# A change to a kernel

A Trainium2 kernel in raw Bass. Each change is traced through the code before it is run; then its result is given, and at the end why.

## The inputs

From the reference program:

~~~python
kernel_name = 'mk_adaln_ffn_d1_seqx_r4_c89a0a'
_drawn_inputs = setup_inputs
def setup_inputs(seed: int=0):
    np.random.seed(seed)
    _w = jnp.asarray
    def _rec_inputs():
        import jax
        import jax.numpy as jnp
        _rk = jax.random.key(seed)
        x = 7.22e-05 + 1 * jax.random.normal(jax.random.fold_in(_rk, 1), (16, 256, 512), jnp.float32)
        _lenS = 256 - jax.random.randint(jax.random.fold_in(_rk, 7), (16,), 0, max(1, 256 // 4) + 1, jnp.int32)
        _lenS2 = 256 - jax.random.randint(jax.random.fold_in(_rk, 8), (16,), 0, max(1, 256 // 4) + 1, jnp.int32)
        cond_2048 = jax.random.bernoulli(jax.random.fold_in(_rk, 11), 0.5063, (16, 512)).astype(jnp.float32)
        return (x, cond_2048)
    x, cond_2048 = _rec_inputs()
    def _L0_cond_setup():
        import jax, jax.numpy as jnp
        import numpy as np
        NH = 8
        NEG = -1e+30
        key = jax.random.key(seed)
        k1, k2, k3, k4 = jax.random.split(key, 4)
        B, D, T = (4, 256, 512)
        x = jax.random.normal(k1, (B, D, T), dtype=jnp.float32)
        mask = jax.random.randint(k2, (B, T), 0, 2).astype(jnp.float32)
        lim = float(np.sqrt(6.0 / (D + D)))
        Wq = jax.random.uniform(k3, (D, D), dtype=jnp.float32, minval=-lim, maxval=lim)
        Wo = jax.random.uniform(k4, (D, D), dtype=jnp.float32, minval=-lim, maxval=lim)
        return {'x': x, 'mask': mask, 'Wq': Wq, 'Wo': Wo}
    _L0_cond_all = _L0_cond_setup()
    _L0_cond_in = {k: v for k, v in _L0_cond_all.items() if k in ('Wq', 'Wo')}
    del _L0_cond_all
    def _L0_ffn_setup():
        import jax, jax.numpy as jnp
        import numpy as np
        B, S, D, I, E, K = (4, 256, 512, 256, 8, 2)
        key = jax.random.key(seed)
        ks = jax.random.split(key, 7)
        def w(k, shape, fan_in):
            return jax.random.normal(k, shape, dtype=jnp.float32) * fan_in ** (-0.5)
        return {'hidden_states': jax.random.normal(ks[0], (B, S, D), dtype=jnp.float32), 'router_w': w(ks[1], (D, E), D), 'gate_up_w': w(ks[2], (E, D, 2 * I), D), 'down_w': w(ks[3], (E, I, D), I), 'shared_gate_w': w(ks[4], (D, I), D), 'shared_up_w': w(ks[5], (D, I), D), 'shared_down_w': w(ks[6], (I, D), I)}
    _L0_ffn_all = _L0_ffn_setup()
    _L0_ffn_in = {k: v for k, v in _L0_ffn_all.items() if k in ('router_w', 'gate_up_w', 'down_w', 'shared_gate_w', 'shared_up_w', 'shared_down_w')}
    del _L0_ffn_all
    return {'x': x, 'cond_2048': cond_2048, 'L0_cond_Wq': _L0_cond_in['Wq'], 'L0_cond_Wo': _L0_cond_in['Wo'], 'L0_ffn_router_w': _L0_ffn_in['router_w'], 'L0_ffn_gate_up_w': _L0_ffn_in['gate_up_w'], 'L0_ffn_down_w': _L0_ffn_in['down_w'], 'L0_ffn_shared_gate_w': _L0_ffn_in['shared_gate_w'], 'L0_ffn_shared_up_w': _L0_ffn_in['shared_up_w'], 'L0_ffn_shared_down_w': _L0_ffn_in['shared_down_w']}
def setup_inputs(seed=0):
    import zlib
    import numpy as np
    out = dict(_drawn_inputs(seed))
    spreads = {}
    factors = {}
    for name, (base, spread) in spreads.items():
        noise = np.random.default_rng([zlib.crc32(name.encode()), seed]).standard_normal(out[name].shape)
        drawn = base * np.exp(spread * noise) if base else spread * noise
        out[name] = jnp.asarray(drawn.astype(out[name].dtype))
    for name, factor in factors.items():
        out[name] = (out[name] * factor).astype(out[name].dtype)
    return out
~~~

## The kernel

This version passes the check below. Parts that the changes do not touch are left out, as marked.

~~~python
from contextlib import ExitStack
import numpy as np
import concourse.bass as bass
from concourse import mybir
ALU = mybir.AluOpType
ACT = mybir.ActivationFunctionType
AX = mybir.AxisListType
F32 = mybir.dt.float32
F32R = mybir.dt.float32r
I32 = mybir.dt.int32
P = 128
BANK = 512
DK = 32
# ... lines 14 to 22 stand in the diff
BANK_OF = dict([(m[0], m[-1]) for m in MISC + MISC_SETUP + MISC_TAIL])
def misc_list(kind):
    return [m for m in MISC
            if not (kind == FIRST and m[0].startswith("prev"))
            and not (kind == PENULT and m[0] == "proj0")
            and not (kind == LAST and m[0] in ("proj0", "proj1", "v0", "max0"))]
def in_bank(uses, name):
    return [m[0] for m in uses if m[-1] == BANK_OF[name]]
def misc_count(b, kind, name):
    before = len(in_bank(MISC_SETUP, name))
    if kind != FIRST:
        middles = b - 2 if kind == LAST else b - 1
        before = before + len(in_bank(misc_list(FIRST), name)) + len(in_bank(misc_list(MIDDLE), name)) * middles
    if kind == LAST:
        before = before + len(in_bank(misc_list(PENULT), name))
    return before + in_bank(misc_list(kind), name).index(name)
def setup_count(name):
    return in_bank(MISC_SETUP, name).index(name)
# ... lines 41 to 44 left out
def build(nc, x, cond, wq, wo, router_w, gate_up_w, down_w, sh_gate_w, sh_up_w, sh_down_w, out):
    B, D, T = x.shape
    E, _, F2 = gate_up_w.shape
    I = F2 // 2
    KD = D // P
    KT = T // P
    NQ = T // P
    G = D // P
    TOKENS = B * D
    TT = TOKENS // P
# ... lines 55 to 57 left out
    with ctx:
        def sb(name, shape, dt=F32):
            return ctx.enter_context(nc.sbuf_tensor(name, shape, dt))
        def sem(name):
            return ctx.enter_context(nc.semaphore(name))
        bank = [ctx.enter_context(nc.psum_tensor(f"bank{i}", [P, BANK], F32)) for i in range(8)]
# ... lines 64 to 68 left out
        shared_loaded = sem("shared_loaded")
        attention = ExitStack()
        ctx.enter_context(attention)
        def sb(name, shape, dt=F32):
            return attention.enter_context(nc.sbuf_tensor(name, shape, dt))
        HPU = 4
        NJ = HPU * NQ
# ... lines 76 to 78 left out
        R_MASK, R_MAX = 3 * DK, 3 * DK + 1
        K_LOGIT, K_ALL = 3 * DK, R_MAX + 2
        STACK_LOADS, MASK_LOADS, MAX_LOADS, SPLIT_STORES = 16 * 6, 16 * 2, 16 * 2, 16 * 2
        ADDS = 6
        logit_bank, key_bank, ctx_bank, misc = bank[0:2], bank[2:4], bank[4:6], bank[6:8]
        w_nat = sb("w_nat", [P, 2, KD, D])
# ... lines 85 to 94 stand in the diff
        qm = sb("qm", [P, T])
        q_hi = [sb(f"q_hi{g}", [P, T], F32R) for g in range(G)]
        q_lo = [sb(f"q_lo{g}", [P, T], F32R) for g in range(G)]
        q_stack = [[sb(f"q_stack{par}_{g}", [P, HPU, T], F32R) for g in range(G)] for par in range(2)]
        k_stack = [[sb(f"k_stack{par}_{g}", [P, HPU, T], F32R) for g in range(G)] for par in range(2)]
# ... lines 100 to 104 left out
        probsT = sb("probsT", [P, NJ, T])
        key_sum = [sb(f"key_sum{g}", [P, HPU, T]) for g in range(G)]
        sums_turned = sb("sums_turned", [P, T // DK, DK])
        inv_sum = sb("inv_sum", [P, T // DK])
        inv_wide = sb("inv_wide", [P, T])
# ... lines 110 to 122 stand in the diff
        max_loaded = [[sem(f"max_loaded{par}_{g}") for g in range(G)] for par in range(2)]
        ident_cleared = sem("ident_cleared")
        ident_ready = sem("ident_ready")
        ones_ready = sem("ones_ready")
        written = [sem(f"misc_written{i}") for i in range(2)]
        emptied = [sem(f"misc_emptied{i}") for i in range(2)]
        qm_ready = sem("qm_ready")
        hi_ready = sem("hi_ready")
        lo_ready = sem("lo_ready")
        logits_written = sem("logits_written")
        logits_reduced = sem("logits_reduced")
        max_hi_ready = sem("max_hi_ready")
        keys_written = sem("keys_written")
        probs_ready = sem("probs_ready")
        weighed = sem("weighed")
        added = sem("added")
        inv_chain = sem("inv_chain")
        normalised = sem("normalised")
        hidden_stored = sem("hidden_stored")
        pool_waits_passed = sem("pool_waits_passed")
        sp_waits_passed = sem("sp_waits_passed")
# ... lines 144 to 152 left out
        def is_int(n, m):
            return isinstance(n, int) and n == m
        def exists(kind, g, du):
            return not (kind == PENULT and g + du > 3) and not (kind == LAST and g + du > 1)
        def place(b, par, g, du):
            db, gg = divmod(g + du, G)
            return b + db, (par + db) % 2, gg
        def nth(b, par, each):
            return (b - par) // 2 * each + each if isinstance(b, int) else each // 2 * b + (each - each // 2 * par)
        def tail(name):
# ... lines 163 to 179 stand in the diff
                    b2, par2, _ = place(b, par, g, -2)
                    sp.wait_ge(stack_loaded[par2][g], nth(b2, par2, STACK_LOADS))
                    passed()
                ready, src, dst = ((hi_ready, q_hi, hi_dram), (lo_ready, q_lo, lo_dram))[part]
                sp.wait_ge(ready, u + 1)
                passed()
                sp.dma_start(dst[g, :, :, :].rearrange("h d t -> (h d) t"), src[g][:, :].bitcast(F32))\
                    .then_inc(split_stored, 16)
            def load_stacks(b, par, g):
                u = 2 * b + g
                if not (isinstance(u, int) and u < 4):
                    sp.wait_ge(keys_written, NJ * (u - 3))
# ... lines 192 to 202 stand in the diff
                                 mask_dram[i, bass.ds(b, 1), :].unsqueeze(1).broadcast_to([1, HPU, T]))\
                        .then_inc(mask_row_loaded[par][g], 16)
            def load_max(par, g, name, count):
                sp.wait_ge(emptied[BANK_OF[name]], count + 1)
                passed()
                for i, part in enumerate((max_hi, max_lo)):
                    dst = q_stack[par][g][R_MAX + i:R_MAX + i + 1, :, :]
                    sp.dma_start(dst.bitcast(F32).rearrange("o h (q p) -> o (h q) p", p=P), part[:, :].bitcast(F32))\
                        .then_inc(max_loaded[par][g], 16)
            def store_hidden(b, copied):
                for i in range(2):
                    sp.wait_ge(emptied[i], copied[i])
                    passed()
# ... lines 216 to 236 stand in the diff
            load_mask_row(0, 0, 1)
            store_split(1, 1, 0, 0)
            store_split(1, 1, 0, 1)
            load_max(0, 0, "first_max0", setup_count("first_max0"))
            for dst, src in zip(shared_in, (sh_gate_w, sh_up_w)):
                sp.dma_start(dst[:, :, :], src.rearrange("(k p) i -> p k i", p=P)).then_inc(shared_loaded, 16)
# ... lines 243 to 260 stand in the diff
            sp.wait_ge(hidden_stored, 16 * B + 16)
        @block.gpsimd
        def _(pool):
            def passed():
                pool.sem_inc(pool_waits_passed, 1)
            nc.gpsimd.memset(ident[:, :], 0.0).then_inc(ident_cleared, 1)
            pool.wait_ge(ident_cleared, 1)
            nc.gpsimd.affine_select(out=ident[:, :], in_=ident[:, :], compare_op=ALU.not_equal, fill=1.0,
                                    base=0, pattern=[[-1, P]], channel_multiplier=1).then_inc(ident_ready, 1)
            pool.wait_ge(mask_loaded, 16)
            nc.gpsimd.tensor_scalar(mask_k[:, :], mask_rows[:, :], MASK_NEG, -MASK_NEG, ALU.mult, ALU.add)\
                .then_inc(mask_split, 1)
            def lower(b, g):
# ... lines 274 to 280 stand in the diff
                    .then_inc(lo_ready, 1)
            def add_probs(b, g, k, pair):
                u = 2 * b + g
                pool.wait_ge(probs_ready, NJ * u + HPU * k + 2 * pair + 2)
# ... lines 285 to 288 left out
                if k == 1:
                    if not (isinstance(u, int) and u < 2):
                        pool.wait_ge(normalised, u - 1)
# ... lines 292 to 295 left out
                    passed()
                    nc.gpsimd.tensor_tensor(total, total, probs(k), ALU.add).then_inc(added, 1)
            for u in range(3):
                lower(*divmod(u, G))
# ... lines 300 to 306 stand in the diff
                            add_probs(b, g, k, pair)
            rows(pool, body)
        @block.tensor
# ... lines 310 to 374 stand in the diff
                        j = (route, [done("prev_hidT0"), done("prev_hidT1")])
                    elif name.startswith("prev_hidT"):
# ... lines 377 to 387 stand in the diff
                nc.tensor.matmul(logit_bank[i % 2][:, :], q_stack[par][g][0:K_LOGIT, h, q * P:(q + 1) * P],
                                 k_stack[par][g][0:K_LOGIT, h, :], start=True, stop=True).then_inc(logits_written, 1)
            def find_keys(b, par, g, j):
                n = NJ * (2 * b + g) + j
                k, h = divmod(j, HPU)
                if j == 0:
                    pe.wait_ge(mask_row_loaded[par][g], nth(b, par, MASK_LOADS))
                    pe.wait_ge(max_loaded[par][g], nth(b, par, MAX_LOADS))
                if not (isinstance(n, int) and n < 2):
                    pe.wait_ge(probs_ready, n - 1)
                nc.tensor.matmul(key_bank[j % 2][:, :], k_stack[par][g][0:K_ALL, h, k * P:(k + 1) * P],
                                 q_stack[par][g][0:K_ALL, h, :], start=True, stop=True).then_inc(keys_written, 1)
            def weigh(b, g, k):
                u = 2 * b + g
                pe.wait_ge(probs_ready, NJ * u + HPU * (k + 1))
                if k == 0 and not (isinstance(u, int) and u < 2):
                    pe.wait_ge(normalised, u - 1)
                for h in range(HPU):
                    last = nc.tensor.matmul(ctx_bank[g][h * DK:(h + 1) * DK, :], vals[g][:, k, h, :],
                                            probsT[:, HPU * k + h, :], start=(k == 0), stop=(k == NQ - 1))
                last.then_inc(weighed, 1)
# ... lines 409 to 419 stand in the diff
            pe.wait_ge(ones_ready, 5)
            for i in range(LEAD):
                find_logits(0, 0, 1, i)
            pe.wait_ge(router_loaded, 16)
            def body(b, kind, par):
                for s in range(2 * NJ):
                    g, j = divmod(s, NJ)
                    du, i = divmod(j + LEAD, NJ)
# ... lines 428 to 434 stand in the diff
                        elif g == 1:
                            weigh(b, 0, NQ - 1)
                        elif kind != FIRST:
                            weigh(b - 1, 1, NQ - 1)
# ... lines 439 to 447 left out
        def _(act):
            def empty(name, count, dst, view=lambda m: m[:, :]):
                i = BANK_OF[name]
                act.wait_ge(written[i], count + 1)
                nc.scalar.activation(dst, view(misc[i]), ACT.Copy).then_inc(emptied[i], 1)
            def upper(b, g, name, count):
# ... lines 454 to 460 stand in the diff
                i = BANK_OF[name]
                act.wait_ge(written[i], count + 1)
                if not is_int(2 * b + g, 0):
                    b1, par1, g1 = place(b, par, g, -1)
                    act.wait_ge(max_loaded[par1][g1], nth(b1, par1, MAX_LOADS))
                nc.scalar.activation(max_hi[:, :], misc[i][0:NJ, 0:P], ACT.Copy, scale=-1.0).then_inc(max_hi_ready, 1)
            def empty_values(b, g, name, count):
                u = 2 * b + g
                if not (isinstance(u, int) and u < 2):
                    act.wait_ge(weighed, NQ * (u - 1))
                empty(name, count, vals[g][:, :, :, :], lambda m: m[:, :].rearrange("p (k h d) -> p k h d", k=NQ, h=HPU))
            def exp(b, g, j):
                u = 2 * b + g
                k, h = divmod(j, HPU)
                act.wait_ge(keys_written, NJ * u + j + 1)
                if not is_int(u, 0):
                    if h == 0:
                        act.wait_ge(weighed, NQ * (u - 1) + k + 1)
                    if h % 2 == 0:
                        act.wait_ge(added, ADDS * (u - 1) + 2 * max(k - 1, 0) + h // 2 + 1)
# ... lines 481 to 487 stand in the diff
                        upper(b + 1, 1, name, c)
                    elif name == "proj0":
                        upper(b + 2, 0, name, c)
                    elif name == "v1":
# ... lines 492 to 500 left out
                    elif name.startswith("prev_hid"):
                        act.wait_ge(hidden_stored, 16 * b)
                        empty(name, c, hid[:, int(name[-1]), :])
            def weights(name, dst):
                empty(name, setup_count(name), dst, lambda m: m[:, :].rearrange("p (k c) -> p k c", k=KD))
            weights("wqT", wqT[:, :, :])
            upper(0, 0, "p0", setup_count("p0"))
# ... lines 508 to 513 stand in the diff
                for s in range(2 * NJ):
                    g, j = divmod(s, NJ)
                    exp(b, g, j)
                    empty_misc(b, kind, par, s)
            rows(act, body)
            act.wait_ge(hidden_stored, 16 * B)
# ... lines 520 to 524 left out
        def _(dve):
# ... lines 526 to 529 left out
                    .then_inc(logits_reduced, 1)
            def lower_max(b, g, name, count):
                i = BANK_OF[name]
                dve.wait_ge(max_hi_ready, 2 * b + g + 1)
# ... lines 534 to 547 stand in the diff
                nc.vector.transpose(sums_turned[:, :, :].rearrange("p c r -> p (c r)"), misc[i][:, :])\
                    .then_inc(emptied[i], 1)
            def invert(name, count, u):
                dve.wait_ge(emptied[BANK_OF[name]], count + 1)
                nc.vector.reciprocal(inv_sum[:, :], sums_turned[:, :, 0]).then_inc(inv_chain, 1)
                dve.wait_ge(inv_chain, 2 * u + 1)
                nc.vector.transpose(inv_wide[:, :], inv_sum[:, :].unsqueeze(2).broadcast_to([P, T // DK, DK]))\
                    .then_inc(inv_chain, 1)
            def normalise(b, g):
                u = 2 * b + g
# ... lines 558 to 585 stand in the diff
                                          misc[i][:, 0:KD * E].rearrange("p (k e) -> p k e", k=KD)).then_inc(emptied[i], 1)
            nc.vector.memset(ones_col[:, :], 1.0).then_inc(ones_ready, 1)
# ... lines 588 to 596 stand in the diff
            for i in range(LEAD):
                reduce(0, 1, i)
            def body(b, kind, par):
                for s in range(2 * NJ):
                    g, j = divmod(s, NJ)
                    du, i = divmod(j + LEAD, NJ)
# ... lines 603 to 609 stand in the diff
            dve.wait_ge(written[BANK_OF["prev_hid1"]], misc_count(B - 1, LAST, "prev_hid1") + 1)
            normalise(B - 1, 1)
            i = BANK_OF["tail_router"]
            dve.wait_ge(written[i], tail("tail_router") + 1)
            nc.vector.tensor_copy(logits_all[:, (B - 1) * KD:B * KD, :],
                                  misc[i][:, 0:KD * E].rearrange("p (k e) -> p k e", k=KD)).then_inc(emptied[i], 1)
        attention.close()
        NT = -(-(2 * TOKENS + E * (P - 1)) // (2 * P)) * 2
        KI = I // P
        def sb(name, shape, dt=F32):
            return ctx.enter_context(nc.sbuf_tensor(name, shape, dt))
        gate_up_sb = sb("gate_up_sb", [P, E * KT, F2])
        down_sb = sb("down_sb", [P, E * KI, T])
        experts_loaded = sem("experts_loaded")
        shared_in_hi, shared_in_lo = ([sb(f"shared_in_{part}{i}", [P, KT, I], F32R) for i in range(2)]
                                      for part in ("hi", "lo"))
        shared_out_hi, shared_out_lo = (sb(f"shared_out_{part}", [P, KI, T], F32R) for part in ("hi", "lo"))
# ... lines 627 to 635 left out
        with routing:
            def rb(name, shape, dt=F32):
                return routing.enter_context(nc.sbuf_tensor(name, shape, dt))
            GROUP = 8
# ... lines 640 to 658 left out
            slots = rb("slots", [P, TT, E])
# ... lines 660 to 693 left out
            def _(sp):
# ... lines 695 to 700 left out
            def _(pool):
# ... lines 702 to 717 left out
                for q in range(2 * TT // GROUP):
# ... lines 719 to 721 left out
                    for k, what in (0, token_no[:, t:t + GROUP]), (2, prob_lo[:, c, t:t + GROUP]):
                        last = nc.gpsimd.tensor_tensor(at_tile[q % 2][:, :, k, :], tile_hot[q % 2][:, :, :],
                                                       what.unsqueeze(2).broadcast_to(wide), ALU.mult)
                    last.then_inc(pool_parts_ready, 1)
            @block2.scalar
            def _(act):
                act.wait_ge(shared_loaded, 48)
                for hi, _, w in shared_parts:
                    nc.scalar.activation(hi[:, :, :], w[:, :, :], ACT.Copy).then_inc(shared_hi_ready, 1)
# ... lines 731 to 733 left out
            def _(pe):
# ... lines 735 to 739 left out
                for q in range(2 * TT // GROUP):
                    pe.wait_ge(tiles_ready, q + 1)
                    pe.wait_ge(pool_parts_ready, q + 1)
                    for k in range(GROUP):
                        n = q * GROUP + k
                        last = nc.tensor.matmul(bank[2][:, 0:3 * NT], at_place[q % 2][:, k, :],
# ... lines 746 to 749 left out
            def _(dve):
# ... lines 751 to 758 left out
                src = logits_all
                for c in range(2):
# ... lines 761 to 768 left out
                    if c == 0:
                        link(v.scalar_tensor_tensor(out=rest[:, :, :], in0=chosen[0][:, :, :], scalar=LOWEST,
                                                    in1=logits_all[:, :, :], op0=ALU.mult, op1=ALU.add))
                        src = rest
# ... lines 773 to 779 left out
                src, step, i = totals, 1, 0
                while step < TT:
                    v.tensor_copy(cum[i][:, 0:step, :], src[:, 0:step, :])
                    link(v.tensor_tensor(cum[i][:, step:TT, :], src[:, step:TT, :], src[:, 0:TT - step, :], ALU.add))
                    src, step, i = cum[i], 2 * step, 1 - i
# ... lines 785 to 814 left out
                for q in range(2 * TT // GROUP):
# ... lines 816 to 825 left out
                    hi = prob_hi[:, c, t:t + GROUP].bitcast(F32).unsqueeze(2).broadcast_to(wide)
# ... lines 827 to 839 left out
        with experts:
# ... lines 841 to 878 left out
            def exists(n):
                return not isinstance(n, int) or 0 <= n < NT
            @block3.gpsimd
            def _(pool):
# ... lines 883 to 896 left out
            def _(dve):
# ... lines 898 to 926 left out
            def _(act):
# ... lines 928 to 953 left out
            def _(sp):
# ... lines 955 to 966 left out
            def _(pe):
# ... lines 968 to 970 left out
                def turn_in(n, i):
# ... lines 972 to 974 left out
                    for k in range(KT):
                        last = nc.tensor.transpose(inT_bank[i][:, k * P:(k + 1) * P],
                                                   rows_scaled[i][:, k * P:(k + 1) * P], ident[:, :])
                    last.then_inc(in_turned, 1)
                def gate_up(n, i, e):
# ... lines 980 to 982 left out
                    for k in range(KT):
# ... lines 984 to 986 left out
                        last = nc.tensor.matmul(gu_bank[i][:, :], rows_T[i][:, k, :], w,
                                                start=(k == 0), stop=(k == KT - 1))
                    last.then_inc(gu_done, 1)
                def turn_h(n, i):
# ... lines 991 to 993 left out
                    for k in range(KI):
                        last = nc.tensor.transpose(hT_bank[i][:, k * P:(k + 1) * P],
                                                   act_h[i][:, k * P:(k + 1) * P], ident[:, :])
                    last.then_inc(h_turned, 1)
                def down(n, i, e):
# ... lines 999 to 1001 left out
                    for k in range(KI):
                        w = down_sb[:, bass.ds(e * KI + k, 1), :].rearrange("p o f -> p (o f)")
                        last = nc.tensor.matmul(out_bank[i][:, :], act_hT[i][:, k, :], w,
# ... lines 1005 to 1019 left out
        with shared:
# ... lines 1021 to 1066 left out
            def _(sp):
# ... lines 1068 to 1072 left out
                def load_x(b, i):
                    if not first_rows(b):
                        sp.wait_ge(x_added, 2 * (b - 1))
                        sp.sem_inc(sp_waits_passed, 1)
                    sp.dma_start(x_in[i][:, :, :], x[bass.ds(b, 1)].rearrange("o (k p) t -> p (o k) t", p=P))\
                        .then_inc(x_in_loaded[i], 16)
# ... lines 1079 to 1095 left out
            def _(act):
# ... lines 1097 to 1125 left out
            def _(pe):
                def products(dst, pairs):
                    for n, (a, b) in enumerate(pairs):
                        last = nc.tensor.matmul(dst, a, b, start=(n == 0), stop=(n == len(pairs) - 1))
                    return last
                def turn_tokens(b, i):
                    pe.wait_ge(tok_loaded[i], 8 * (b - i) + 16)
                    for h in range(2):
                        if not first_rows(b, 1):
                            pe.wait_ge(tokT_lo_ready, 2 * b - 1 + h)
                        for k in range(2):
                            for m in range(KD):
                                c = k * D + m * P
                                last = nc.tensor.transpose(bank[h][:, c:c + P],
                                                           tok[i][:, m, (2 * h + k) * P:(2 * h + k + 1) * P], ident[:, :])
                        last.then_inc(tok_turned, 1)
                def gate_up(b, i):
# ... lines 1143 to 1145 left out
                    for hi, lo, dst in zip(shared_in_hi, shared_in_lo, (gate_bank[i], up_bank[i])):
                        for m in range(KI):
                            last = products(dst[:, m * D:(m + 1) * D],
# ... lines 1149 to 1212 left out
                def add_up(b, i):
                    for h in range(KD):
                        rows = [expert_row[c][i][h] for c in range(2)]
                        dve.wait_ge(row_gathered[i][h], 16 * (b - i) + 32)
                        nc.vector.tensor_tensor(rows[0][:, :], rows[0][:, :], rows[1][:, :],
                                                ALU.add).then_inc(row_sum_ready, 1)
                    dve.wait_ge(x_in_loaded[i], 8 * (b - i) + 16)
                    for h in range(KD):
                        rows = [expert_row[c][i][h] for c in range(2)]
                        dve.wait_ge(row_sum_ready, 2 * b + h + 1)
                        nc.vector.tensor_tensor(rows[0][:, :], rows[0][:, :], x_in[i][:, h, :], ALU.add)\
                            .then_inc(x_added, 1)
                    for h in range(KD):
                        rows = [expert_row[c][i][h] for c in range(2)]
                        n = 2 * b + h
                        dve.wait_ge(x_added, n + 1)
                        dve.wait_ge(shared_done, n + 1)
                        if not first_rows(b, 1):
                            dve.wait_ge(out_stored[h], 16 * b)
                        nc.vector.tensor_tensor(total[h][:, :], sum_bank[h][:, :], rows[0][:, :], ALU.add)\
                            .then_inc(total_ready, 1)
# ... lines 1234 to 1246 left out
def kernel(**inputs):
# ... lines 1248 to 1251 left out
    arrays, args = {}, []
    for name in _INS:
        a = np.ascontiguousarray(inputs[name])
        arrays[f"in_{name}"] = a
        args.append(nc.dram_tensor(f"in_{name}", a.shape, mybir.dt.from_np(a.dtype), kind="ExternalInput").ap())
    shape = inputs["x"].shape
    args.append(nc.dram_tensor("out_0", shape, F32, kind="ExternalOutput").ap())
# ... lines 1259 to 1261 left out
~~~

## The check

Each version is built for the chip and then run in the instruction-level simulator with its race detector on. The run must end, and the outputs must be finite and agree with the reference within bounds. A version can fail by a data race, a semaphore race, a deadlock, NaN or inf, wrong values, a read of memory that it has not written, or a refusal by the build. The simulator fills memory that was never written with NaN and refuses most reads of bytes that still belong to an earlier tile. The race detector takes semaphore waits and drains, with what follows from them, as order. Queue order serves between TensorE's matmuls and transposes, except in the row-tile case below; on another engine it does not order a compute instruction's write after an earlier compute instruction's read, whatever the distance. It also counts as data races, when nothing orders them, two engines on one PSUM bank and 32-partition quadrant, reads included; two matmuls from different row tiles of one tiling mode into one bank and quadrant; and two Pool instructions in which different Q7 cores both read or both write the same 16 partitions, the cores being counted from each operand's start partition. A wait on an engine's compute instruction covers its earlier compute instructions. Most reads of SBUF or PSUM bytes last written under another tensor's name are refused, padding included.

## Change 1, to the kernel above

~~~diff
--- before.py
+++ after.py
@@ -14,9 +14,12 @@
 NEG = -1e30
 LOWEST = -3.0e38
 FIRST, MIDDLE, PENULT, LAST = range(4)
-MISC = [("v1", 7, 0), ("prev_sums1", 9, 1), ("proj1", 10, 0), ("max1", 11, 1), ("prev_hid0", 14, 0),
-        ("prev_hid1", 16, 1), ("prev_hidT0", 19, 0), ("prev_hidT1", 21, 1), ("v0", 23, 0), ("sums0", 25, 1),
-        ("proj0", 26, 0), ("max0", 27, 1), ("prev_router", 30, 0)]
+MISC = [("v1", (2, 3), 0), ("proj1", (4, 7), 1), ("prev_sums1", (9,), 0), ("prev_hid0", (10, 14), 1),
+        ("max1", (11,), 0),
+        ("prev_hid1", (16, 18), 0), ("proj0", (19, 20), 1), ("prev_hidT0", (22,), 0), ("v0", (23, 24), 1),
+        ("sums0", (25,), 0), ("prev_hidT1", (26,), 1), ("max0", (27,), 0), ("prev_router", (28, 30, 31), 0)]
+MASKED_AT = {"proj1": 8, "proj0": 21}
+EMPTIED_AT = {"proj1": 8, "proj0": 22}
 MISC_SETUP = [("wqT", 0), ("p0", 1), ("p1", 0), ("first_v0", 1), ("woT", 0), ("p2", 1), ("first_max0", 0)]
 MISC_TAIL = [("tail_sums1", 1), ("tail_hid0", 0), ("tail_hid1", 1), ("tail_hidT0", 0), ("tail_hidT1", 1),
              ("tail_router", 0)]
@@ -85,10 +88,10 @@
         wqT = sb("wqT", [P, KD, D])
         woT = sb("woT", [P, KD, D])
         router_sb = sb("router_sb", [P, KT, E])
-        x_row = sb("x_row", [P, KD, T])
+        x_row = [sb(f"x_row{par}", [P, KD, T]) for par in range(2)]
         mask_rows = sb("mask_rows", [B, T])
         mask_k = sb("mask_k", [B, T])
-        mask_wide = sb("mask_wide", [P, T])
+        mask_wide = [sb(f"mask_wide{par}", [P, T]) for par in range(2)]
         mask_dram = nc.dram_tensor("mask_dram", [2, B, T], F32)
         hi_dram, lo_dram = (nc.dram_tensor(f"{part}_dram", [G, HPU, DK, T], F32) for part in ("hi", "lo"))
         qt = [sb(f"qt{g}", [P, T]) for g in range(G)]
@@ -110,13 +113,14 @@
         ctxn = sb("ctxn", [P, G, T])
         hid = sb("hid", [P, KD, T])
         hidT = sb("hidT", [P, KD, KT, P])
-        x_loaded = sem("x_loaded")
+        x_loaded = [sem(f"x_loaded{par}") for par in range(2)]
         weights_loaded = [sem(f"weights_loaded{i}") for i in range(2)]
         router_loaded = sem("router_loaded")
         mask_loaded = sem("mask_loaded")
         mask_split = sem("mask_split")
         mask_stored = sem("mask_stored")
-        wide_loaded = sem("wide_loaded")
+        wide_loaded = [sem(f"wide_loaded{par}") for par in range(2)]
+        head_loaded = [sem(f"head_loaded{h}") for h in range(HPU)]
         split_stored = sem("split_stored")
         stack_loaded = [[sem(f"stack_loaded{par}_{g}") for g in range(G)] for par in range(2)]
         mask_row_loaded = [[sem(f"mask_row_loaded{par}_{g}") for g in range(G)] for par in range(2)]
@@ -163,17 +167,32 @@
             return tail_count(B, name)
         def four(m):
             return m[:, :].rearrange("p (k c) -> p k c", c=P)
+        def fill_stacks(eng, par, g):
+            hi, lo = (part[g, :, :, :].rearrange("h d t -> d h t") for part in (hi_dram, lo_dram))
+            for stack, parts in ((k_stack[par][g], (hi, hi, lo)), (q_stack[par][g], (hi, lo, hi))):
+                for r, part in enumerate(parts):
+                    eng.dma_start(stack[r * DK:(r + 1) * DK, :, :].bitcast(F32), part)\
+                        .then_inc(stack_loaded[par][g], 16)
         @block.sync
         def _(sp):
             def passed():
                 sp.sem_inc(sp_waits_passed, 1)
-            def load_x(b):
-                if not is_int(b, 0):
-                    sp.wait_ge(qm_ready, 2 * b)
+            def load_x(b, par):
+                if not (isinstance(b, int) and b < 2):
+                    sp.wait_ge(qm_ready, 2 * b - 2)
                     passed()
-                sp.dma_start(x_row[:, :, :], x[bass.ds(b, 1)].rearrange("o (k p) t -> p (o k) t", p=P))\
-                    .then_inc(x_loaded, 16)
-                sp.dma_start(mask_wide[:, :], cond[bass.ds(b, 1), :].broadcast_to([P, T])).then_inc(wide_loaded, 16)
+                sp.dma_start(x_row[par][:, :, :], x[bass.ds(b, 1)].rearrange("o (k p) t -> p (o k) t", p=P))\
+                    .then_inc(x_loaded[par], 16)
+                sp.dma_start(mask_wide[par][:, :], cond[bass.ds(b, 1), :].broadcast_to([P, T]))\
+                    .then_inc(wide_loaded[par], 16)
+            def load_heads(g):
+                sp.wait_ge(lo_ready, 1)
+                for h in range(HPU):
+                    for stack, parts in ((k_stack[0][g], (q_hi[g], q_hi[g], q_lo[g])),
+                                         (q_stack[0][g], (q_hi[g], q_lo[g], q_hi[g]))):
+                        for r, part in enumerate(parts):
+                            sp.dma_start(stack[r * DK:(r + 1) * DK, h, :].bitcast(F32),
+                                         part[h * DK:(h + 1) * DK, :].bitcast(F32)).then_inc(head_loaded[h], 16)
             def store_split(b, par, g, part):
                 u = 2 * b + g
                 if part == 0 and not (isinstance(u, int) and u < 2):
@@ -192,11 +211,7 @@
                     passed()
                 sp.wait_ge(split_stored, SPLIT_STORES * (u + 1))
                 passed()
-                hi, lo = hi_dram[g, :, :, :].rearrange("h d t -> d h t"), lo_dram[g, :, :, :].rearrange("h d t -> d h t")
-                for stack, parts in ((k_stack[par][g], (hi, hi, lo)), (q_stack[par][g], (hi, lo, hi))):
-                    for r, part in enumerate(parts):
-                        sp.dma_start(stack[r * DK:(r + 1) * DK, :, :].bitcast(F32), part)\
-                            .then_inc(stack_loaded[par][g], 16)
+                fill_stacks(sp, par, g)
             def load_mask_row(b, par, g):
                 for i, stack in enumerate((q_stack[par][g], k_stack[par][g])):
                     sp.dma_start(stack[R_MASK:R_MASK + 1, :, :].bitcast(F32),
@@ -216,21 +231,18 @@
                 sp.dma_start(hidden[bass.ds(b * D, D), :].rearrange("(k p) t -> p k t", p=P), hid[:, :, :])\
                     .then_inc(hidden_stored, 16)
             sp.sem_inc(hidden_stored, 16)
+            sp.sem_inc(split_stored, SPLIT_STORES)
+            sp.sem_inc(stack_loaded[0][0], STACK_LOADS)
             sp.dma_start(w_nat[:, 0, :, :], wq.rearrange("(m p) d -> p m d", p=P)).then_inc(weights_loaded[0], 16)
-            load_x(0)
+            load_x(0, 0)
             sp.dma_start(mask_rows[:, :], cond).then_inc(mask_loaded, 16)
+            load_x(1, 1)
             sp.dma_start(w_nat[:, 1, :, :], wo.rearrange("(m p) d -> p m d", p=P)).then_inc(weights_loaded[1], 16)
             sp.dma_start(router_sb[:, :, :], router_w.rearrange("(k p) e -> p k e", p=P)).then_inc(router_loaded, 16)
-            store_split(0, 0, 0, 0)
-            store_split(0, 0, 0, 1)
-            load_stacks(0, 0, 0)
-            load_x(1)
-            store_split(0, 0, 1, 0)
-            store_split(0, 0, 1, 1)
-            load_stacks(0, 0, 1)
             sp.wait_ge(mask_split, 1)
             for i, part in enumerate((mask_rows, mask_k)):
                 sp.dma_start(mask_dram[i, :, :], part[:, :]).then_inc(mask_stored, 16)
+            load_heads(0)
             sp.wait_ge(ones_ready, 5)
             sp.wait_ge(mask_stored, 32)
             load_mask_row(0, 0, 0)
@@ -243,18 +255,19 @@
             sp.dma_start(shared_out[:, :, :], sh_down_w.rearrange("(k p) d -> p k d", p=P)).then_inc(shared_loaded, 16)
             def body(b, kind, par):
                 for g in range(G):
-                    if g == 1 and exists(kind, 1, 3):
-                        load_x(b + 2)
+                    if g == 0 and exists(kind, 1, 3):
+                        load_x(b + 2, par)
                     if exists(kind, g, 2):
                         load_stacks(*place(b, par, g, 2))
                         load_mask_row(*place(b, par, g, 2))
                     if g == 1 and kind != FIRST:
                         store_hidden(b - 1, [misc_count(b, kind, f"prev_hid{i}") + 1 for i in range(2)])
+                    if exists(kind, g, 3):
+                        store_split(*place(b, par, g, 3), 0)
                     if exists(kind, g, 1):
                         name = f"max{1 - g}"
                         load_max(*place(b, par, g, 1)[1:], name, misc_count(b, kind, name))
                     if exists(kind, g, 3):
-                        store_split(*place(b, par, g, 3), 0)
                         store_split(*place(b, par, g, 3), 1)
             rows(sp, body)
             store_hidden(B - 1, [tail(f"tail_hid{i}") + 1 for i in range(2)])
@@ -274,7 +287,10 @@
                 u = 2 * b + g
                 pool.wait_ge(hi_ready, u + 1)
                 passed()
-                if not (isinstance(u, int) and u < 2):
+                if is_int(u, 2):
+                    for loaded in head_loaded:
+                        pool.wait_ge(loaded, STACK_LOADS)
+                elif not (isinstance(u, int) and u < 2):
                     pool.wait_ge(split_stored, SPLIT_STORES * (u - 1))
                     passed()
                 nc.gpsimd.tensor_tensor(q_lo[g][:, :], qm[:, :], q_hi[g][:, :].bitcast(F32), ALU.subtract)\
@@ -300,7 +316,7 @@
             def body(b, kind, par):
                 for g in range(G):
                     for k in range(1, NQ):
-                        if k == NQ - 1 and exists(kind, g, 3):
+                        if k == 2 and exists(kind, g, 3):
                             b3, _, g3 = place(b, par, g, 3)
                             lower(b3, g3)
                         for pair in range(2):
@@ -310,65 +326,75 @@
         def _(pe):
             def turn(dst, src, n=P):
                 return nc.tensor.transpose(dst, src, ident[0:n, 0:n])
-            def turn_blocks(dst, src, n):
-                for k in range(n):
+            def turn_blocks(dst, src, ks):
+                for k in ks:
                     last = turn(dst[:, k * P:(k + 1) * P], src(k))
                 return last
-            def turn_weights(m, i):
+            def share(n, part, parts):
+                return range(part * n // parts, (part + 1) * n // parts)
+            def turn_weights(m, part, parts, i):
                 pe.wait_ge(weights_loaded[i], 16)
                 for k in range(KD):
                     for j in range(KD):
                         c = k * D + j * P
                         last = turn(m[:, c:c + P], w_nat[:, i, j, k * P:(k + 1) * P])
                 return last
-            def project_q(m, b, g):
-                pe.wait_ge(x_loaded, 16 * (b + 1))
-                for k in range(KD):
-                    last = nc.tensor.matmul(m[:, :], wqT[:, k, g * P:(g + 1) * P], x_row[:, k, :],
+            def project_q(m, part, parts, b, par, g):
+                if part == 0:
+                    pe.wait_ge(x_loaded[par], nth(b, par, 16))
+                for k in share(KD, part, parts):
+                    last = nc.tensor.matmul(m[:, :], wqT[:, k, g * P:(g + 1) * P], x_row[par][:, k, :],
                                             start=(k == 0), stop=(k == KD - 1))
                 return last
-            def turn_values(m, b, g):
-                pe.wait_ge(hi_ready, 2 * b + g + 1)
-                return turn_blocks(m, lambda k: qt[g][:, k * P:(k + 1) * P], NQ)
-            def turn_max(m, b, g):
+            def turn_values(m, part, parts, b, g):
+                if part == 0:
+                    pe.wait_ge(hi_ready, 2 * b + g + 1)
+                return turn_blocks(m, lambda k: qt[g][:, k * P:(k + 1) * P], share(NQ, part, parts))
+            def turn_max(m, part, parts, b, g):
                 pe.wait_ge(logits_reduced, NJ * (2 * b + g + 1))
                 return turn(m[0:NJ, 0:P], row_max[g][:, :])
-            def add_up(m, b, g):
+            def add_up(m, part, parts, b, g):
                 pe.wait_ge(added, ADDS * (2 * b + g + 1))
                 for h in range(HPU):
                     last = nc.tensor.matmul(m[h * DK:(h + 1) * DK, :], ones_col[:, :], key_sum[g][:, h, :],
                                             start=True, stop=True)
                 return last
-            def hidden_half(m, b, e):
-                pe.wait_ge(normalised, 2 * b + 2)
-                for g in range(G):
+            def hidden_half(m, part, parts, b, e):
+                for g in share(G, part, parts):
+                    pe.wait_ge(normalised, 2 * b + g + 1)
                     last = nc.tensor.matmul(m[:, :], woT[:, g, e * P:(e + 1) * P], ctxn[:, g, :],
                                             start=(g == 0), stop=(g == G - 1))
                 return last
-            def turn_hidden(m, e, copied):
-                pe.wait_ge(emptied[BANK_OF[f"prev_hid{e}"]], copied)
-                return turn_blocks(m, lambda k: hid[:, e, k * P:(k + 1) * P], KT)
-            def route(m, copied):
-                for e in range(KD):
-                    pe.wait_ge(emptied[BANK_OF[f"prev_hidT{e}"]], copied[e])
-                    for k in range(KT):
-                        last = nc.tensor.matmul(m[:, e * E:(e + 1) * E], hidT[:, e, k, :], router_sb[:, k, :],
-                                                start=(k == 0), stop=(k == KT - 1))
+            def turn_hidden(m, part, parts, e, copied):
+                if part == 0:
+                    pe.wait_ge(emptied[BANK_OF[f"prev_hid{e}"]], copied)
+                return turn_blocks(m, lambda k: hid[:, e, k * P:(k + 1) * P], share(KT, part, parts))
+            def route(m, part, parts, copied):
+                for n in share(KD * KT, part, parts):
+                    e, k = divmod(n, KT)
+                    if k == 0:
+                        pe.wait_ge(emptied[BANK_OF[f"prev_hidT{e}"]], copied[e])
+                    last = nc.tensor.matmul(m[:, e * E:(e + 1) * E], hidT[:, e, k, :], router_sb[:, k, :],
+                                            start=(k == 0), stop=(k == KT - 1))
                 return last
+            def use_part(name, count, part, parts, f, *args):
+                i = BANK_OF[name]
+                if part == 0 and not is_int(count, 0):
+                    pe.wait_ge(emptied[i], count)
+                last = f(misc[i], part, parts, *args)
+                if part == parts - 1:
+                    last.then_inc(written[i], 1)
             def use(name, count, f, *args):
-                i = BANK_OF[name]
-                if not is_int(count, 0):
-                    pe.wait_ge(emptied[i], count)
-                f(misc[i], *args).then_inc(written[i], 1)
-            def use_misc(b, kind, slot):
+                use_part(name, count, 0, 1, f, *args)
+            def use_misc(b, kind, par, slot):
                 done = lambda n: misc_count(b, kind, n) + 1
-                for name, s, _ in misc_list(kind):
-                    if s != slot:
+                for name, slots, _ in misc_list(kind):
+                    if slot not in slots:
                         continue
                     job = {
                         "v1": (turn_values, b, 1), "v0": (turn_values, b + 1, 0),
                         "prev_sums1": (add_up, b - 1, 1), "sums0": (add_up, b, 0),
-                        "proj1": (project_q, b + 1, 1), "proj0": (project_q, b + 2, 0),
+                        "proj1": (project_q, b + 1, 1 - par, 1), "proj0": (project_q, b + 2, par, 0),
                         "max1": (turn_max, b, 1), "max0": (turn_max, b + 1, 0),
                         "prev_hid0": (hidden_half, b - 1, 0), "prev_hid1": (hidden_half, b - 1, 1)}
                     if name == "prev_router":
@@ -377,11 +403,14 @@
                         j = (turn_hidden, int(name[-1]), done(f"prev_hid{name[-1]}"))
                     else:
                         j = job[name]
-                    use(name, misc_count(b, kind, name), *j)
+                    use_part(name, misc_count(b, kind, name), slots.index(slot), len(slots), *j)
             def find_logits(b, par, g, i):
                 n = NJ * (2 * b + g) + i
                 h, q = divmod(i, NQ)
-                if i == 0:
+                if isinstance(n, int) and n < NJ:
+                    if q == 0:
+                        pe.wait_ge(head_loaded[h], STACK_LOADS)
+                elif i == 0:
                     pe.wait_ge(stack_loaded[par][g], nth(b, par, STACK_LOADS))
                 if not (isinstance(n, int) and n < 2):
                     pe.wait_ge(logits_reduced, n - 1)
@@ -409,11 +438,11 @@
             pe.wait_ge(ident_ready, 1)
             use("wqT", setup_count("wqT"), turn_weights, 0)
             pe.wait_ge(emptied[BANK_OF["wqT"]], setup_count("wqT") + 1)
-            use("p0", setup_count("p0"), project_q, 0, 0)
-            use("p1", setup_count("p1"), project_q, 0, 1)
+            use("p0", setup_count("p0"), project_q, 0, 0, 0)
+            use("p1", setup_count("p1"), project_q, 0, 0, 1)
             use("first_v0", setup_count("first_v0"), turn_values, 0, 0)
             use("woT", setup_count("woT"), turn_weights, 1)
-            use("p2", setup_count("p2"), project_q, 1, 0)
+            use("p2", setup_count("p2"), project_q, 1, 1, 0)
             for i in range(NJ):
                 find_logits(0, 0, 0, i)
             use("first_max0", setup_count("first_max0"), turn_max, 0, 0)
@@ -428,7 +457,7 @@
                     if exists(kind, g, du + 1):
                         find_logits(*place(b, par, g, du + 1), i)
                     find_keys(b, par, g, j)
-                    use_misc(b, kind, s)
+                    use_misc(b, kind, par, s)
                     if j % HPU == 1:
                         if j > HPU:
                             weigh(b, g, j // HPU - 1)
@@ -454,7 +483,10 @@
                 u = 2 * b + g
                 act.wait_ge(qm_ready, u + 1)
                 empty(name, count, qt[g][:, :])
-                if not (isinstance(u, int) and u < 2):
+                if is_int(u, 2):
+                    for loaded in head_loaded:
+                        act.wait_ge(loaded, STACK_LOADS)
+                elif not (isinstance(u, int) and u < 2):
                     act.wait_ge(split_stored, SPLIT_STORES * (u - 1))
                 nc.scalar.activation(q_hi[g][:, :], qm[:, :], ACT.Copy).then_inc(hi_ready, 1)
             def upper_max(b, par, g, name, count):
@@ -481,7 +513,7 @@
                 nc.scalar.activation(probsT[:, j, :], key_bank[j % 2][:, :], ACT.Exp, scale=SCALE).then_inc(probs_ready, 1)
             def empty_misc(b, kind, par, slot):
                 for name, s, _ in misc_list(kind):
-                    if s + (2 if name.startswith("proj") else 0) != slot:
+                    if EMPTIED_AT.get(name, s[-1]) != slot:
                         continue
                     c = misc_count(b, kind, name)
                     if name == "proj1":
@@ -508,6 +540,11 @@
             upper(0, 1, "p1", setup_count("p1"))
             empty_values(0, 0, "first_v0", setup_count("first_v0"))
             weights("woT", woT[:, :, :])
+            for ready, src, dst in ((hi_ready, q_hi[1], hi_dram), (lo_ready, q_lo[1], lo_dram)):
+                act.wait_ge(ready, 2)
+                act.dma_start(dst[1, :, :, :].rearrange("h d t -> (h d) t"), src[:, :].bitcast(F32)).then_inc(split_stored, 16)
+            act.wait_ge(split_stored, 2 * SPLIT_STORES)
+            fill_stacks(act, 0, 1)
             upper(1, 0, "p2", setup_count("p2"))
             upper_max(0, 0, 0, "first_max0", setup_count("first_max0"))
             def body(b, kind, par):
@@ -534,14 +571,14 @@
                 nc.vector.scalar_tensor_tensor(out=max_lo[:, :], in0=misc[i][0:NJ, 0:P], scalar=-1.0,
                                                in1=max_hi[:, :].bitcast(F32), op0=ALU.mult, op1=ALU.subtract)\
                     .then_inc(emptied[i], 1)
-            def mask_q(b, g, name, count):
+            def mask_q(b, par, g, name, count):
                 u = 2 * b + g
                 i = BANK_OF[name]
-                dve.wait_ge(wide_loaded, 16 * (b + 1))
+                dve.wait_ge(wide_loaded[par], nth(b, par, 16))
                 if not is_int(u, 0):
                     dve.wait_ge(lo_ready, u)
                 dve.wait_ge(written[i], count + 1)
-                nc.vector.tensor_tensor(qm[:, :], misc[i][:, :], mask_wide[:, :], ALU.mult).then_inc(qm_ready, 1)
+                nc.vector.tensor_tensor(qm[:, :], misc[i][:, :], mask_wide[par][:, :], ALU.mult).then_inc(qm_ready, 1)
             def turn_sums(name, count):
                 i = BANK_OF[name]
                 dve.wait_ge(written[i], count + 1)
@@ -558,28 +595,28 @@
                 dve.wait_ge(inv_chain, 2 * u + 2)
                 dve.wait_ge(weighed, NQ * (u + 1))
                 nc.vector.tensor_tensor(ctxn[:, g, :], ctx_bank[g][:, :], inv_wide[:, :], ALU.mult).then_inc(normalised, 1)
-            def do_misc(b, kind, slot):
+            def do_misc(b, kind, par, slot):
                 g, j = divmod(slot, NJ)
                 names = [m[0] for m in misc_list(kind)]
                 proj, maxi = f"proj{1 - g}", f"max{1 - g}"
                 sums, bs, gs = ("prev_sums1", b - 1, 1) if g == 0 else ("sums0", b, 0)
+                if proj in names and slot == MASKED_AT[proj]:
+                    b3, par3, g3 = place(b, par, g, 3)
+                    mask_q(b3, par3, g3, proj, misc_count(b, kind, proj))
                 if sums in names:
                     c = misc_count(b, kind, sums)
                     if j == 9:
                         turn_sums(sums, c)
                     if j == 10:
                         invert(sums, c, 2 * bs + gs)
-                if j == 10 and proj in names:
-                    b3, _, g3 = place(b, 0, g, 3)
-                    mask_q(b3, g3, proj, misc_count(b, kind, proj))
                 if j == 11 and maxi in names:
                     b1, _, g1 = place(b, 0, g, 1)
                     lower_max(b1, g1, maxi, misc_count(b, kind, maxi))
-                if j == 11 and sums in names:
+                if j == 12 and sums in names:
                     if g == 1 and kind != FIRST:
                         dve.wait_ge(written[BANK_OF["prev_hid1"]], misc_count(b, kind, "prev_hid1") + 1)
                     normalise(bs, gs)
-                if slot == 30 and kind != FIRST:
+                if slot == 31 and kind != FIRST:
                     i, c = BANK_OF["prev_router"], misc_count(b, kind, "prev_router")
                     dve.wait_ge(written[i], c + 1)
                     nc.vector.tensor_copy(logits_all[:, bass.ds((b - 1) * KD, KD), :],
@@ -588,9 +625,9 @@
             for stacks in k_stack:
                 for stack in stacks:
                     nc.vector.memset(stack[R_MASK:P, :, :].bitcast(F32), 1.0).then_inc(ones_ready, 1)
-            mask_q(0, 0, "p0", setup_count("p0"))
-            mask_q(0, 1, "p1", setup_count("p1"))
-            mask_q(1, 0, "p2", setup_count("p2"))
+            mask_q(0, 0, 0, "p0", setup_count("p0"))
+            mask_q(0, 0, 1, "p1", setup_count("p1"))
+            mask_q(1, 1, 0, "p2", setup_count("p2"))
             for i in range(NJ):
                 reduce(0, 0, i)
             lower_max(0, 0, "first_max0", setup_count("first_max0"))
@@ -603,7 +640,7 @@
                     if exists(kind, g, du + 1):
                         bb, _, gg = place(b, par, g, du + 1)
                         reduce(bb, gg, i)
-                    do_misc(b, kind, s)
+                    do_misc(b, kind, par, s)
             rows(dve, body)
             turn_sums("tail_sums1", tail("tail_sums1"))
             invert("tail_sums1", tail("tail_sums1"), UNITS - 1)
~~~

### Trace

1. Hunks in order.
 - MISC: slot tuples, new bank numbers, MASKED_AT, EMPTIED_AT.
 - x_row, mask_wide, x_loaded, wide_loaded doubled by parity; head_loaded[0..3] new.
 - fill_stacks factored out; load_x(b, par); load_heads(g) SBUF to SBUF.
 - SP preamble: sem_inc of split_stored by 32 and of stack_loaded[0][0] by 96; order changed; unit 0 and 1 stores and loads removed from SP.
 - SP body: load_x at g==0; store_split part 0 before load_max.
 - Pool lower: unit 2 waits head_loaded; lower at k == 2.
 - PE: jobs split into parts; find_logits for unit 0 waits head_loaded.
 - ACT: upper unit 2 waits head_loaded; emptying slots; ACT issues unit 1's stores and stack loads.
 - DVE: mask_q by parity, slots moved, normalise at j==12, router at 31.

2. Bank alternation of MISC. While a group is open over slots, no other use may start in its bank and quadrant. Bank 0: v1 (2,3), prev_sums1 9, max1 11, prev_hid1 16-18, prev_hidT0 22, sums0 25, max0 27, prev_router 28-31. Bank 1: proj1 4-7, prev_hid0 10-14, proj0 19-20, v0 23-24, prev_hidT1 26. All disjoint, and list order matches slot order within each bank, so misc_count is right. Setup banks are wqT 0, p0 1, p1 0, first_v0 1, woT 0, p2 1, first_max0 0, unchanged. The tail starts with tail_sums1 on bank 1 and tail_hid0 on 0; tail_count is in omitted lines 41 to 44 and goes by bank, it appears.

3. Split jobs: `share(2, part, 4)` for proj1: part 0 gives range(0,0), which is empty. project_q then returns `last` unbound? project_q with parts = len((4,7)) = 2: share(2,0,2)=range(0,1), then range(1,2). The tuple lists slots, not a span. prev_hid0 (10,14): 2 parts, g=0 then g=1. prev_hid1 (16,18): 2. v1: 2 parts of 2 blocks. prev_hidT0 has one part. prev_router: 3 parts over KD*KT = 8: range(0,2), (2,5), (5,8). No part is empty. KD = 256/128 = 2, KT = 4, NQ = 4.

4. Does start=(k==0) for e=1 in route clear e=0's bits? e=0 is complete at n=3 and e=1 opens at n=4; clearing leaves data. No other matmul hits bank 0 between. Closed by `e, k = divmod(n, KT)`.

5. prev_hid0 part 0 at slot 10 waits normalised 2(b-1)+1, unit g=0 of b-1, done there. Part 1 at slot 14 waits normalised 2b. DVE normalises unit (b-1,1) at slot 12. It needs inv_chain and weighed NQ*(u+1). weigh(b-1,1,3) runs at PE slot 1. DVE slot 12 precedes: turn_sums at 9 (written by PE slot 9), invert 10, lower_max at 11 needs max1 written at PE slot 11 which waits logits_reduced NJ*(2b+2).

6. Logit timing: LEAD is omitted, but du is 0 or 1 from divmod(j+LEAD, 16). DVE slot 11 comes after reduce in that slot, and max1 at slot 11 for unit (b,1) needs all 16 reduced. Before, max1 was at slot 11 too, and max0 at 27. Unchanged in slot. In the old code DVE normalised at slot 11, after lower_max; now one slot later. The PE at 14 needs it: by then PE has issued find_logits to slot 14 and DVE needs only logits up to slot 12. No cycle. weigh(b,1,0) in slot g=1, j=5 waits normalised u-1 with u=2b+1, i.e. 2b: normalised at slot 12. Fine. weigh(b,0,0) at j about 5 waits normalised 2b-1, unit (b-1,0), done in the previous row at slot 28 for g=1. Fine.

7. At g==1, `dve.wait_ge(written[BANK_OF["prev_hid1"]], ...+1)` at slot 28 protects ctxn of unit (b,0) against prev_hid reads. BANK_OF prev_hid1 = 0 now, count in bank 0. Does it cover prev_hid0, in bank 1? Both are PE instructions and the wait on the later one covers the earlier. And ctxn[:,1] written at slot 12 of the next row: read by prev_hid of the earlier row, ordered by the same wait. The tail wait uses BANK_OF too, `misc_count(B - 1, LAST, "prev_hid1") + 1`; written[0] later rises, fine.

8. DVE sums0 at j==9 of g=1 is slot 25, invert 26, normalise 28; sums1 at 9, 10, 12. invert waits emptied[0] >= count+1, with prev_sums1 in bank 0; turn_sums increments it. Can another engine's increment of emptied[0] meet that? Order in bank is serial through written and emptied, and max1 at slot 11 waits emptied[0] >= its count. Closed.

9. proj1: PE parts at 4 and 7. MASKED_AT 8: DVE mask_q at slot 8 waits written[1] >= c+1 and lo_ready >= u, with u = 2b+3. lo_ready u means lower for unit 2b+2 finished. Pool lower for (b,g=0)'s g+3 = unit 2b+3; unit 2b+2 was lowered in the previous row's g=1. ACT upper at slot 8 waits qm_ready u+1, after exp(slot 8). Pool lower(2b+3) at k==2 in g=0: before add_probs with k=2. It waits hi_ready 2b+4. ACT upper at slot 8 needs split_stored SPLIT_STORES*(u-1), i.e. 32*(2b+2).

10. Who stores unit 2b+1 for that? For b=0: split_stored needs 64: SP adds 32, ACT adds 32 for unit 1. Fine; for u=2 it waits head_loaded[0..3] >= 96 instead, since q_hi[0] is read by load_heads. head count: 6 DMAs per h, 16 each, 96 = STACK_LOADS. Good. For u=4, split_stored 32*3 = 96: SP's store of unit 2. Store of unit 2 happens where? The passing preamble has `store_split(1, 1, 0, 0)`. Semaphore increments: 32 artificial, 32 unit 1, 32 unit 2. Could 64 be met by unit 2's stores instead of unit 1's? ACT waits `split_stored, 2 * SPLIT_STORES` after issuing unit 1. Unit 2's q_hi is produced by upper(1,0,"p2"), which comes after that wait in ACT order, so the unit 2 store cannot begin before 64 is reached. And Pool's lower(3) wait 64 likewise.

11. SP stack counts: stack_loaded[0][0] gets an artificial 96; unit 4's logits then wait nth = 192. Does an SP sem_inc at start race with anything? Unit 0 logits do not wait it. store_split(b2 = place -2) waits stack_loaded[par2][g] nth(...): for unit 2 (b=1,g=0), place(1,1,0,-2): divmod(-2,2) = (-1,0), b2 = 0, par 0, g 0; needs 96, met by the artificial increment. It guards the dram copy hi_dram[0], which unit 0 no longer uses. For unit 3, stack_loaded[1 mod..][1] = [0][1] 96 from ACT's fill. Good. load_max(0,0) writes q_stack rows 97, 98, untouched by heads' rows 0 to 95. Row 96 by load_mask_row(0,0,0).

12. load_heads's wait is `lo_ready, 1`: covers q_lo[0]. For q_hi[0]: Pool lower waited hi_ready, transitively ordered. Called only for g=0. Source `part[h*DK:(h+1)*DK, :]` is [32,512]; q dst `stack[r*DK:(r+1)*DK, h, :]` is [32,512], both F32 via bitcast. Same bytes as the old path, dram being "(h d) t" read as "d h t". Legal.

13. qm reuse: DVE mask_q(2) waits lo_ready 2. Does ACT's hi_ready(2) wait on lo matter? It waits qm_ready. Setup deadlock test. ACT order: wqT, upper0, upper1, first_v0, woT, stores unit 1, wait split 64, fill, upper p2. DVE: mask_q(1,1,0,"p2") after lo_ready 2, PE p2 before unit 0 logits; p2 on bank 1 waits first_v0 emptied. No cycle: SP load_heads waits lo_ready 1 after mask_split (Pool; mask_k before lower). Pool: mask_split then lower 0, 1, 2. Pool lower(2) waits hi_ready 3, from ACT upper p2, which waits head_loaded. SP load_heads precedes and does not wait ACT's upper p2. Good. SP then store_split(1,...) waits hi_ready 3, fine. first_max0 empties by lower_max on DVE after max_hi.

14. ones memset on k_stack rows 96 to 127 by DVE; fill_stacks and load_heads write rows 0 to 95 only. ACT DMA before ones_ready is disjoint. fill for unit 1: hi_dram was written by ACT's own DMA, waited. Was ACT's DMA of q_lo after lo_ready 2? yes.

15. Later uses of q_hi[1] by upper(3): split_stored 64 covers unit 1 stores. q_hi[0] at u=2 covered. qt[g]: upper's `empty` writes qt[g] while turn_values reads. proj1 upper for unit 2b+3 writes qt[1] at ACT slot 8; v1 for unit (b,1) = 2b+1 reads qt[1] at slots 2,3. ACT waits written[1] for proj1, a PE instruction issued at 7, after v1. Ordered. v1 waits hi_ready 2b+2. proj0: unit 2b+4 writes qt[0] at ACT slot 22, but v0 for unit 2b+2 reads qt[0] at slots 23-24!

16. Follow it. Old list: v0 at 23, proj0 at 26 emptied at 28: qt[0] read for unit 2b+2 before overwritten. New: proj0 (19,20), `EMPTIED_AT = {"proj1": 8, "proj0": 22}`, v0 (23, 24). upper(b+2, 0) at ACT slot 22: `empty(name, count, qt[g][:, :])` into qt[0], waiting only qm_ready 2b+5 and written[1]. PE at slot 23 turns qt[0], wanting unit 2b+2. `pe.wait_ge(hi_ready, 2 * b + g + 1)` with (b+1, 0) is 2b+3, already met. PE slot 23 vs ACT slot 22: find_keys at slot 23 waits probs_ready n-1, i.e. exp of slot 21 complete. The ACT slot 22 write is after that exp, thus unordered with the PE read at 23; by slot 24 (exp 22 awaited, with the write after it) still not ordered for the read.

17. Is qt[0]'s content meant otherwise? job: "v0": (turn_values, b+1, 0); reads qt[0] of unit 2b+2; "proj0" is project_q b+2. So yes, hi_ready for unit 2b+2 was long ago. First trip: b=0, FIRST, qt[0] holds unit 2 (from p2); proj0 writes unit 4. Nothing orders the write against slot 23's reads: the v0 empty wait `emptied[1]` >= count of v0! v0 follows proj0 in bank 1, so PE waits emptied[1] for proj0.

18. That wait corrects step 16: ACT's qt[0] `empty` increments emptied[1], and v0's part 0 waits for it. So the order is fixed, write then read: v0 then reads unit 4's values in place of unit 2's. Unless emptied[1] is raised otherwise: proj0's increment is the only one. So no race, but values of the wrong batch row. vals[0] for b=1 would hold batch 2's projection.

19. Does anything else cure it? mask_q at 21 writes qm only; the qt list is `[sb(f"qt{g}") for g in range(G)]`, one per g. Values for batch rows 1 to 14 come from batch b+1; in PENULT proj0 is absent, so the last row is right. Finite results, large deviation in attention, reaching hidden states and routing.

20. Remaining: x_row[par] reuse. load_x(b+2, par) waits qm_ready 2(b+2)-2 = 2b+2: unit 2b+1 masked, so PE has read x_row[par] of b. Batch b+1 lives in 1-par, and proj1 reads x_row[1-par]. mask_wide likewise. Fine. Preamble load_x(1,1) has no wait and a fresh buffer. SBUF grows by 4 KiB plus 2 KiB a partition; the total cannot be formed, with omitted lines.

21. Weighing: deadlock and races were not found. The certain fault is proj0 overwriting qt[0] before v0 reads it, ordered by emptied[1], so wrong finite numbers are the forecast; the residual doubt is the omitted v0 lines in ACT and the space total.

Verdict before the run: it gives wrong values (chance of passing: 5 in 100).

### Result

The version deadlocked.

~~~text
DeadlockException: Deadlock detected!
simulate(): machine quiescent with 6 timeline(s) still parked — deadlock:
  Core 0: ACT waits for PE, PE waits for SP, SP waits for ACT.
  The program has branches, so an instruction said to be still to come may never run.
  Core 0: ACT is stuck at I-3357 (RegisterAlu, just before kernel.py:513): keys_written (Sem141) is 64 and must be >= 65. PE I-1405 (Matmult, kernel.py:427) adds 1 on each pass of its loop, and PE is stuck in that loop at I-1829; 159 more instructions would add to it.
  Core 0: PE is stuck at I-1829 (EventSemaphore, just before kernel.py:427): max_loaded0_0 (Sem124) is 32 and must be >= 64. SP I-291 (DMACopy, kernel.py:225) would add 16, but comes 10 instructions after I-268, where SP is stuck; 3 more instructions would add to it.
  Core 0: SP is stuck at I-268 (EventSemaphore, just before kernel.py:231): misc_emptied1 (Sem134) is 11 and must be >= 12. ACT I-3146 (Activation, kernel.py:481) adds 1 on each pass of its loop, and ACT is stuck in that loop at I-3357; 23 more instructions would add to it.
  Core 0: PL is stuck at I-766 (EventSemaphore, just before kernel.py:309): probs_ready (Sem142) is 64 and must be >= 70. ACT I-3078 (Activation, kernel.py:513) adds 1 on each pass of its loop, and ACT is stuck in that loop at I-3357; 159 more instructions would add to it.
  Core 0: DVE is stuck at I-4379 (TensorReduce, kernel.py:566): logits_written (Sem138) is 86 and must be >= 87. PE I-1393 (Matmult, kernel.py:417) adds 1 on each pass of its loop, and PE is stuck in that loop at I-1829; 138 more instructions would add to it.
~~~

## Trying a fix

SP is stuck at I-268 in `store_hidden`, with `misc_emptied1` at 11 and 12 wanted. The change puts prev_hid0 in bank 1 and prev_hid1 in bank 0, but `sp.wait_ge(emptied[i], copied[i])` still pairs index i with bank i. For b=1, prev_hid1 counts in bank 0: 4 setup + 4 FIRST + index 3 + 1 = 12. Bank 1 reaches only 3 + 3 + 5 = 11. So SP never issues unit 4's `load_max`; PE misses `max_loaded0_0` 64, ACT `keys_written` 65, and row 2's proj1 never supplies the twelfth emptying. The wait must carry each name's bank; the new MISC may stay. The tail pairs agree already but share the function. Steps 16 and 18 show a hidden second fault: v0 must precede proj0's emptying.

~~~diff
--- before.py
+++ after.py
@@ -17,5 +17,5 @@
 MISC = [("v1", (2, 3), 0), ("proj1", (4, 7), 1), ("prev_sums1", (9,), 0), ("prev_hid0", (10, 14), 1),
         ("max1", (11,), 0),
-        ("prev_hid1", (16, 18), 0), ("proj0", (19, 20), 1), ("prev_hidT0", (22,), 0), ("v0", (23, 24), 1),
+        ("prev_hid1", (16, 18), 0), ("v0", (17, 18), 1), ("proj0", (19, 20), 1), ("prev_hidT0", (22,), 0),
         ("sums0", (25,), 0), ("prev_hidT1", (26,), 1), ("max0", (27,), 0), ("prev_router", (28, 30, 31), 0)]
 MASKED_AT = {"proj1": 8, "proj0": 21}
@@ -226,6 +226,6 @@
                         .then_inc(max_loaded[par][g], 16)
             def store_hidden(b, copied):
-                for i in range(2):
-                    sp.wait_ge(emptied[i], copied[i])
+                for i, count in copied:
+                    sp.wait_ge(emptied[i], count)
                     passed()
                 sp.dma_start(hidden[bass.ds(b * D, D), :].rearrange("(k p) t -> p k t", p=P), hid[:, :, :])\
@@ -262,5 +262,6 @@
                         load_mask_row(*place(b, par, g, 2))
                     if g == 1 and kind != FIRST:
-                        store_hidden(b - 1, [misc_count(b, kind, f"prev_hid{i}") + 1 for i in range(2)])
+                        store_hidden(b - 1, [(BANK_OF[f"prev_hid{i}"], misc_count(b, kind, f"prev_hid{i}") + 1)
+                                             for i in range(2)])
                     if exists(kind, g, 3):
                         store_split(*place(b, par, g, 3), 0)
@@ -271,5 +272,5 @@
                         store_split(*place(b, par, g, 3), 1)
             rows(sp, body)
-            store_hidden(B - 1, [tail(f"tail_hid{i}") + 1 for i in range(2)])
+            store_hidden(B - 1, [(BANK_OF[f"tail_hid{i}"], tail(f"tail_hid{i}") + 1) for i in range(2)])
             sp.wait_ge(hidden_stored, 16 * B + 16)
         @block.gpsimd
~~~

Each hidden-store wait now pairs a count with its own bank, and both emptyings are reached by ACT slot 18. v0 at 17 and 18 reads `qt[0]` before proj0 replaces it at 22; bank 1 is free from 14. Emptying v0 needs weighing 3 of unit 2b, which PE issues at slot 17, so no cycle appears. The counts keep slot order and no space is added. The risk lies in left-out lines, the tail and later blocks, none of which this run reached. Chance of passing: 80 in 100.

The patched version deadlocked.

~~~text
DeadlockException: Deadlock detected!
simulate(): machine quiescent with 16 timeline(s) still parked — deadlock:
  Core 0: PE waits for ACT, ACT waits for PE.
  The program has branches, so an instruction said to be still to come may never run.
  Core 0: PE is stuck at I-2895 (Matmult, kernel.py:329): misc_emptied1 (Sem134) is 79 and must be >= 128. ACT I-3980 (Activation, kernel.py:482) would add 1, but comes 1 instruction after I-3978, where ACT is stuck.
  Core 0: ACT is stuck at I-3978 (Activation, kernel.py:482): misc_written0 (Sem131) is 128 and must be >= 129. PE I-2898 (Matmult, kernel.py:329) would add 1, but comes 3 instructions aft
~~~

### A second try, on top of the first

The run shows the first fault gone: every row's loop has passed, and the first patch missed another place of the same slip. The message is cut in its ACT line. PE waits for `misc_emptied1` 128. At the tail, bank 0 starts from 4 + 4 + 13·8 + 8 + 7 = 127, so tail_hid0 copied makes 128. Bank 1 starts from 3 + 3 + 13·5 + 4 + 2 = 77; tail_sums1 and tail_hid1 bring 79. `turn_hidden` waits on `emptied[BANK_OF[f"prev_hid{e}"]]`, which for e=0 the change made bank 1, while `MISC_TAIL` keeps tail_hid0 in bank 0. ACT awaits tail_hidT0, number 129 of bank 0. The tail's count and bank must agree. Its call is likely in left-out lines, so swapping the two tail_hid banks in `MISC_TAIL` is the smallest repair.

~~~diff
--- before.py
+++ after.py
@@ -22,5 +22,5 @@
 EMPTIED_AT = {"proj1": 8, "proj0": 22}
 MISC_SETUP = [("wqT", 0), ("p0", 1), ("p1", 0), ("first_v0", 1), ("woT", 0), ("p2", 1), ("first_max0", 0)]
-MISC_TAIL = [("tail_sums1", 1), ("tail_hid0", 0), ("tail_hid1", 1), ("tail_hidT0", 0), ("tail_hidT1", 1),
+MISC_TAIL = [("tail_sums1", 1), ("tail_hid0", 1), ("tail_hid1", 0), ("tail_hidT0", 0), ("tail_hidT1", 1),
              ("tail_router", 0)]
 BANK_OF = dict([(m[0], m[-1]) for m in MISC + MISC_SETUP + MISC_TAIL])
~~~

Both tail_hid banks now match those of prev_hid, so `turn_hidden` waits for 79 on bank 1 and 128 on bank 0, and both are reached before the transposes. The hidT banks in `route` agree already, and `store_hidden` looks its banks up. tail_hid0 follows tail_sums1 in bank 1 and needs its normalisation anyway. The risk is a bank fixed in left-out tail lines, or a fault in the values, which no run has yet compared. Chance of passing: 86 in 100.

The patched version passed the check.

The run confirms that the waits, the tail's included, are met and that the values agree; the patched version was not run on a chip. The patches cure both the bank mismatches and v0's read of `qt[0]` after its overwriting, though no run tested the v0 hunk alone. The tail's call of `turn_hidden` is among the lines left out, so its part in the second deadlock is read from the message, whose 128 on `misc_emptied1` is the count of tail_hid0 plus one. It gives up the change's slots 23 and 24 for v0. `turn_hidden` still takes the tail's bank from `prev_hid{e}`, so a lookup by the tail's own name would be sturdier.

## Why change 1 failed

A count from `misc_count` or `tail` means something only on the semaphore of the bank that `BANK_OF` gives for the same name. The rule comes from `in_bank`, which counts only uses of that bank. Before the change prev_hid{i} and tail_hid{i} both lay in bank i, which protected `store_hidden` and `turn_hidden` alike.

The other wrong wait of row b=1, 8 on `emptied[0]` for prev_hid0, was already met by setup and the FIRST row, so it guarded nothing.

The second fault has its own rule: there is one `qt[g]` for each g, so v0 must read unit 2b+2 before `upper` copies unit 2b+4 in. The old slots, 23 for v0 and 26 for proj0, kept that.

On a chip the bank mismatch would hang too: the Trainium skill's page on debugging hangs names unsatisfiable semaphore waits as a cause.

The trace in hindsight. No step visited `store_hidden`. Step 2 checked only that the uses of each new bank do not overlap and stand in slot order; it named tail_hid0's bank 0 without setting it against the wait in `turn_hidden`. Step 7 checked only DVE waits, which use `BANK_OF`, and step 13 sought a cycle only in the setup; step 21 then said no deadlock was found and wrongly forecast a run that ends with finite wrong numbers. It was assumed that every consumer finds the bank by the name that it counts.

Steps 15, 18 and 19 hold by the code: v0 waits for proj0's emptying in bank 1, and so reads `qt[0]` after `upper(b+2, 0)` overwrote it. Both deadlocks came before any output could be compared. The patched version lacks this fault: v0 stands at slots 17 and 18, ahead of proj0 at 19 and its emptying at 22. Step 16's lack of order, which step 17 began by repeating, was rightly withdrawn in step 18.

To carry over. When a table moves uses between PSUM banks, find every wait that indexes the bank's semaphore by anything but the name it counts, the tail's included, and count the increments against the value it demands, for one row and for the tail.
